# A change to a kernel

A Trainium2 kernel in raw Bass. Each change is traced through the code before it is run; then its result is given, and at the end why.

## The inputs

From the reference program:

~~~python
kernel_name = 'mk_xattn_ffn_d2_seqx_r4_9eacf6'
~~~

The reference program's inputs, by name, type and shape:

~~~text
x: float32 [8, 100, 256]
ctx_768: float32 [8, 361, 192]
mask_BxS2_bf1: bool [8, 361]
L0_xattn_Wq: float32 [256, 256]
L0_xattn_bq: float32 [256]
L0_xattn_Wk: float32 [192, 256]
L0_xattn_bk: float32 [256]
L0_xattn_Wv: float32 [192, 256]
L0_xattn_bv: float32 [256]
L0_xattn_Wo: float32 [256, 256]
L0_xattn_bo: float32 [256]
L0_ffn_Wg: float32 [256, 8]
L0_ffn_bg: float32 [8]
L0_ffn_W1: float32 [8, 256, 1024]
L0_ffn_b1: float32 [8, 1024]
L0_ffn_W2: float32 [8, 1024, 256]
L0_ffn_b2: float32 [8, 256]
L1_xattn_g_norm: float32 [256]
L1_xattn_Wq: float32 [256, 512]
L1_xattn_Wkv: float32 [192, 1024]
L1_xattn_null_kv: float32 [2, 64]
L1_xattn_q_scale: float32 [64]
L1_xattn_k_scale: float32 [64]
L1_xattn_Wo: float32 [512, 256]
L1_xattn_g_out: float32 [256]
L1_ffn_router_w: float32 [64, 256]
L1_ffn_e_bias: float32 [64]
L1_ffn_Wg: float32 [64, 256, 128]
L1_ffn_Wu: float32 [64, 256, 128]
L1_ffn_Wd: float32 [64, 128, 256]
L1_ffn_SWg: float32 [256, 256]
L1_ffn_SWu: float32 [256, 256]
L1_ffn_SWd: float32 [256, 256]
~~~

## The kernel

This version passes the check below. Parts that the changes do not touch are left out, as marked.

~~~python
import numpy as np
import concourse.bass as bass
from concourse import mybir
F32 = mybir.dt.float32
F32R = mybir.dt.float32r
I32 = mybir.dt.int32
U32 = mybir.dt.uint32
U8 = mybir.dt.uint8
ACT = mybir.ActivationFunctionType
ALU = mybir.AluOpType
AX = mybir.AxisListType
P = 128
B, NQ, D = 8, 100, 256
NKV, DC = 361, 192
DCC = DC // 2
DREST = DC - 128
FULL, TAIL = 2, NKV - 2 * P
EPS = 1e-5
# ... lines 19 to 22 left out
NPB = 4
SLOT_V = 3 * 512
def build(nc, a):
    sb = nc.alloc_sbuf_tensor
    sem = nc.alloc_semaphore
    psum = nc.alloc_psum_tensor("psum", [P, 8, 512], F32)
    x = sb("x", [NQ, B + 1, D], F32)
    ident = sb("ident", [P, P], F32)
    ones_row = sb("ones_row", [1, P], F32)
    eps_col = sb("eps_col", [P, 1], F32)
    stats = sb("stats", [NQ, B + 1, 6], F32)
    mv = sb("mv", [NQ, B, 2], F32)
    rstd = sb("rstd", [NQ, B], F32)
    std = sb("std", [NQ, B], F32)
# ... lines 37 to 42 left out
    qm_at = nc.sbuf_base
# ... lines 44 to 54 left out
    o_tok = sb("o_tok", [NQ, 512], F32)
# ... lines 56 to 61 left out
    CTX0 = B + 1
    xn = sb("xn", [NQ, D], F32)
    xnT = sb("xnT", [P, 2, NQ], F32)
# ... lines 65 to 116 left out
    top_weight = sb("top_weight", [NQ, B], F32)
# ... lines 118 to 129 left out
    HD1, SCALE1 = 64, 8.0
    FLT_MAX = float(np.finfo(np.float32).max)
    flat = lambda t: t[:, :, :].rearrange("p a b -> p (a b)")
    two = lambda v: v[:, 0:1024].rearrange("p (c n) -> p c n", c=2)
    wk1, wv1 = (two(vals_arena[:, 6 * SLOT_V + k * 1024:]) for k in range(2))
    wk1_high, wk1_low, wv1_high, wv1_low = (
        two(nc.alloc_sbuf_tensor_at(n, [P, 1024], F32R, offset=qm_at + 4 * 1024 * k)[:, :])
        for k, n in enumerate(("wk1_high", "wk1_low", "wv1_high", "wv1_low")))
    ctxT_full = nc.alloc_sbuf_tensor_at("ctxT_full", [P, 2, NKV], F32, offset=qm_at + 4 * 1024 * 4)
# ... lines 139 to 144 stand in the diff
    ctxT_high, ctxT_low = ([nc.alloc_sbuf_tensor_at(f"ctxT_{n}{p}", [P, 2, NKV], F32R, offset=at[p])
                            for p in range(2)] for n, at in (
        ("high", (ctxT_at, probs_at + 4 * (3 * D + 2 * (NKV + 3)))),
        ("low", (probs_at + 4 * 3 * D, probsT1_at))))
    mask_bias = [flat(ctx_nat[p])[0:NQ, 0:NKV + 1] for p in range(2)]
    wo1 = sb("wo1", [P, 4, D], F32)
    g_norm = sb("g_norm", [NQ, D], F32)
    g_out = sb("g_out", [NQ, D], F32)
    turn = sb("turn", [NQ, NPB], F32)
    pool_turn = sb("pool_turn", [1, 1], F32)
    flt_max = sb("flt_max", [NQ, 1], F32)
    mask_u8 = sb("mask_u8", [NQ, B + 1, NKV], U8)
    null_row = sb("null_row", [P, HD1], F32)
    null_col = sb("null_col", [P, 1], F32)
    null_ss = sb("null_ss", [P, 1], F32)
    q_scale_col = sb("q_scale_col", [P, 1], F32)
    k_scale_col = sb("k_scale_col", [P, 1], F32)
    q1_scale = sb("q1_scale", [P, 1], F32)
    key_ss = sb("key_ss", [P, 3, 8], F32)
    q_ss = sb("q_ss", [NQ, 8], F32)
    row_max = sb("row_max", [NQ, B], F32)
# ... lines 166 to 219 left out
    ln_stats, ln_std = sem("ln_stats"), sem("ln_std")
# ... lines 221 to 223 left out
    ctxT_in_psum, ctxT_ready = sem("ctxT_in_psum"), sem("ctxT_ready")
    xn_ready, xnT_in_psum, xnT_ready = sem("xn_ready"), sem("xnT_in_psum"), sem("xnT_ready")
# ... lines 226 to 244 left out
    y_gathered = [sem(f"y_gathered{p}") for p in range(2)]
    x2_added, x2_step = sem("x2_added"), sem("x2_step")
    w1x_high, w1x_split = sem("w1x_high"), sem("w1x_split")
    ctxT_split = sem("ctxT_split")
# ... lines 249 to 255 left out
    v1_in_psum = sem("v1_in_psum")
    v1_stored = sem("v1_stored")
    q1_in_psum = sem("q1_in_psum")
    k1_squared = sem("k1_squared")
    k1_ss = sem("k1_ss")
    k1_norm = sem("k1_norm")
    k1_inv = sem("k1_inv")
    k1_scaled = sem("k1_scaled")
    q1_squared = sem("q1_squared")
    q1_factor = sem("q1_factor")
    q1_ss = sem("q1_ss")
    q1_norm = sem("q1_norm")
    q1_inv = sem("q1_inv")
    q1_scaled = sem("q1_scaled")
    kT1_stored = sem("kT1_stored")
    kT1_in_psum = sem("kT1_in_psum")
    k1_in_psum = sem("k1_in_psum")
    qT1_stored = sem("qT1_stored")
    qT1_in_psum = sem("qT1_in_psum")
# ... lines 275 to 324 left out
    NK1 = NKV + 1
# ... lines 326 to 343 left out
            s.stats_ready = sem("L1_stats_ready")
    A1 = Attn1()
    ctxT_ps = psum[0:DCC, 0:2, 0:NKV]
    ctxT1_ps = psum[:, 0:2, 0:NKV]
    k_ps = psum[:, 2:4, 0:NKV]
    v_ps = psum[:, 4:6, :].rearrange("p a (t n) -> p (a t) n", t=2)
    xnT_ps = psum[:, 6, 0:2 * NQ].rearrange("p (c n) -> p c n", c=2)
# ... lines 351 to 357 stand in the diff
    o_ps = psum[:, 6, 0:4 * NQ].rearrange("p (g n) -> p g n", g=4)
    y_ps = psum[:, 7, :]
    rows = [P, P, TAIL]
    rows1 = [P, P, TAIL + 1]
    def sp_load0(sp):
        sp.dma_start(x[:, 1:B + 1, :], a["x"].rearrange("b q d -> q b d")).then_inc(x_loaded, 16)
        sp_ctx(sp, 0, 0)
# ... lines 365 to 374 left out
        for dst, src in (
            (wo0[:, :, :], a["L0_xattn_Wo"].rearrange("(c p) n -> p c n", p=P)),
            (bo0_rows, a["L0_xattn_bo"].rearrange("(o n) -> o n", o=1).broadcast_to([NQ, D])),
        ):
            sp.dma_start(dst, src).then_inc(wo0_loaded, 16)
    def sp_ctx(sp, b, p):
# ... lines 381 to 383 left out
        sp.dma_start(ctx_nat[p][0:TAIL, FULL, 0:DC], src[FULL * P:NKV, :]).then_inc(ctx_loaded[p], 16)
    def sp_ctx1(sp, b, p):
        sp_ctx(sp, b, p)
        src = a["ctx_768"][b][:, P:DC]
        sp.dma_start(ctx_nat[p][:, 0:FULL, DC:2 * P], src[0:FULL * P, :].rearrange("(t p) d -> p t d", p=P)
                     ).then_inc(ctx_loaded[p], 16)
        sp.dma_start(ctx_nat[p][0:TAIL, FULL, DC:2 * P], src[FULL * P:NKV, :]).then_inc(ctx_loaded[p], 16)
    def sp_project0(sp):
        with sp.Fori(1, B // 2) as i:
            for p in range(2):
                sp.wait_ge(ctxT_in_psum, 2 * i + p - 1)
                sp_ctx(sp, 2 * i + p, p)
        sp.wait_ge(ctxT_in_psum, B - 1)
        sp.sem_inc(ctx_loaded[0], 32)
    def pool_consts(pool):
        nc.gpsimd.memset(ident[:, :], 0.0).then_inc(consts_ready, 1)
        nc.gpsimd.memset(headmask[:, :], 1.0).then_inc(consts_ready, 1)
        nc.gpsimd.memset(eps_col[:, :], EPS).then_inc(consts_ready, 1)
# ... lines 402 to 422 left out
    def mark(ins):
        dve_steps[0] += 1
        ins.then_inc(dve_step, 1)
    def marked(dve):
        dve.wait_ge(dve_step, dve_steps[0])
    def step(dve, ins):
        mark(ins)
        marked(dve)
    def dve_ln_finish(dve, n_std):
        for b in range(B):
            nc.vector.bn_aggr(mv[:, b, :], stats[:, b + 1, :]).then_inc(ln_stats, 1)
        dve.wait_ge(ln_std, n_std)
        step(dve, nc.vector.reciprocal(rstd[:, :], std[:, :]))
    def act_std(act, k):
        act.wait_ge(ln_stats, B * (k + 1))
        act.wait_ge(consts_ready, N_FIRST)
        nc.scalar.activation(std[:, :], mv[:, :, 1], ACT.Sqrt, bias=eps_col[0:NQ, :]).then_inc(ln_std, 1)
    def dve_project0(dve):
        dve.wait_ge(consts_ready, N_HEADMASK)
        step(dve, nc.vector.tensor_reduce(parity[:, :], headmask[:, :].rearrange("p (i r) -> p r i", r=2), AX.X, ALU.max))
        nc.vector.tensor_scalar(parity[:, :], parity[:, :], SCALE0, None, ALU.mult).then_inc(parity_ready, 1)
# ... lines 444 to 498 left out
    def act_project0(act):
# ... lines 500 to 509 left out
        with act.Fori(0, B // 2) as i:
            for p in range(2):
                b = 2 * i + p
                act.wait_ge(k_in_psum, b + 1)
                for m in range(2):
                    nc.scalar.activation(A0.kT[:, m, bass.ds(b * NKV, NKV)], k_ps[:, m, :], ACT.Identity,
                                         bias=bk0[:, m:m + 1]).then_inc(k_stored, 1)
                take_ctx(b + 1, 1 - p)
                act.wait_ge(q_in_psum, b + 1)
                for m in range(2):
                    for r in range(2):
                        nc.scalar.activation(q0_all[:, r, m, bass.ds(b * NQ, NQ)], q_ps[:, m, :], ACT.Identity,
                                             bias=bq0m[:, r, m:m + 1], scale=parity[:, r:r + 1]).then_inc(q_stored, 1)
# ... lines 523 to 534 left out
    def pe_attend0(pe):
        def scores(m):
            if m > 0:
                pe.wait_ge(A0.clipped, 2 * m)
            b, c, heads = quad0(m)
            for strip, r in heads:
                at = slice(32 * strip, 32 * strip + 32)
# ... lines 542 to 553 left out
        def weighted(m):
            b, c, heads = quad0(m)
# ... lines 556 to 558 left out
            for t in range(3):
                for strip, r in heads:
                    h = head0(c, strip, r)
                    at = 32 * (h % 4)
# ... lines 563 to 600 left out
    def act_attend0(act):
        def exps(n):
            act.wait_ge(A0.clamped, 2 * n + 2)
            for hh in range(2):
                row = probs[:, n % NPB, hh, 0:NKV]
# ... lines 606 to 645 left out
    def dve_attend0(dve):
# ... lines 647 to 657 left out
        def normalise(b):
            dve.wait_ge(A0.tok_ready, b + 1)
            heads = y_ps[0:NQ, :].rearrange("q (h e) -> q h e", e=32)
# ... lines 661 to 665 left out
        def add(b):
# ... lines 667 to 733 left out
    def dve_gate(dve):
# ... lines 735 to 751 left out
        each = back.unsqueeze(1).broadcast_to([NQ, B, E0])
# ... lines 753 to 756 left out
        nc.vector.tensor_tensor(logits[:, :, :], logits[:, :, :], top, ALU.subtract).then_inc(g_centred, 1)
# ... lines 758 to 774 left out
        before = route_a[:, :].rearrange("p (b e k) -> p b e k", b=B, e=E0)
# ... lines 776 to 785 left out
    def act_gate(act):
        act.wait_ge(ln_stats, 2 * B)
        nc.scalar.activation(std[:, B - 1:B], mv[:, B - 1:B, 1], ACT.Sqrt, bias=eps_col[0:NQ, :]).then_inc(ln_std, 1)
        for k in range(B // 2):
            act.wait_ge(xnT_in_psum, B + 2 * k + 2)
            nc.scalar.activation(xnT0[:, :, 2 * k * NQ:2 * (k + 1) * NQ].rearrange("p c (b n) -> p b c n", b=2),
                                 xnT_all_ps[k], ACT.Copy).then_inc(xnT_ready, 2)
        act.wait_ge(g_centred, 1)
        nc.scalar.activation(logits[:, :, :], logits[:, :, :], ACT.Exp).then_inc(g_exp, 1)
    def pe_gate(pe):
        pe.wait_ge(gate_loaded, 32)
        pe.wait_ge(A0.added, B)
        for b in range(B):
            pe.wait_ge(xn_ready, B + b + 1)
# ... lines 800 to 802 left out
            last.then_inc(xnT_in_psum, 1)
        for b in range(B):
            pe.wait_ge(xnT_ready, B + 2 * (b // 2) + 2)
# ... lines 806 to 812 left out
    def pool_dispatch(pool):
        pool.wait_ge(slots_ready, 2)
        pool.wait_ge(xn_ready, 2 * B)
        pool.wait_ge(xs_cleared, 32)
        for b in range(B):
            nc.gpsimd.indirect_dma_start(
                out=xs_dram, out_offset=bass.IndirectOffsetOnAxis(ap=slot[:, b:b + 1], axis=0),
                in_=xn_all[:, b, :], in_offset=None).then_inc(xs_scattered, 16)
    def split_ctx1(pool, n, p):
        pool.wait_ge(ctxT_ready, n)
        nc.gpsimd.tensor_tensor(ctxT_low[p][:, :, :], ctxT_full[:, :, :], ctxT_high[p][:, :, :].bitcast(F32), ALU.subtract
                                ).then_inc(ctxT_split, 1)
    def pool_project1(pool):
        pool.wait_ge(ys_stored, 16 * all_blocks(pool) + 16)
        nc.gpsimd.tensor_tensor(pool_turn[:, :], ones_row[0:1, 0:1], ones_row[0:1, 0:1], ALU.mult)
        def gather(b):
            nc.gpsimd.indirect_dma_start(
                out=y_tok[:, b % 2, :], out_offset=None, in_=ys_dram,
                in_offset=bass.IndirectOffsetOnAxis(ap=slot[:, b:b + 1], axis=0)).then_inc(y_gathered[b % 2], 16)
# ... lines 832 to 838 stand in the diff
    def all_blocks(e):
        return e.value_load(per_expert_i[0:1, 2, E0 - 1:E0], min_val=E0, max_val=NBLK)
    def each_block(e, run):
        def within(n):
            return nc.s_assert_within(n, 0, NBLK - 1, skip_runtime_bounds_check_because=
                                      "all experts take NBLK blocks at most")
        e.wait_ge(slots_ready, 1)
        with e.Fori(0, E0 // 2) as i:
            for p in range(2):
                blocks = e.value_load(per_expert_i[0:1, 0, bass.ds(2 * i + p, 1)], min_val=1, max_val=MAXB)
                first = e.value_load(per_expert_i[0:1, 1, bass.ds(2 * i + p, 1)], min_val=0, max_val=NBLK - 1)
                run(first, i, p, True)
                with e.If(blocks > 1):
                    run(within(first + 1), i, p, False)
                    with e.If(blocks > 2):
                        with e.Fori(2, MAXB) as k:
                            with e.If(blocks > k):
                                run(within(first + k), i, p, False)
    def sp_experts(sp):
# ... lines 858 to 865 left out
        def block(n, i, p, first):
# ... lines 867 to 872 left out
            sp.dma_start(ys_dram[bass.ds(n * P, P), :], ys_rows).then_inc(ys_stored, 16)
# ... lines 874 to 876 left out
    def transpose_ctx1(pe, p, loaded):
        pe.wait_ge(ctx_loaded[p], 32 * (B // 2 + 1 - p) + 2 * loaded)
        for t in range(3):
            cols = slice(t * P, t * P + rows[t])
            nc.tensor.transpose(ctxT1_ps[:, 0, cols], ctx_nat[p][0:rows[t], t, 0:P], ident[0:rows[t], 0:rows[t]])
            last = nc.tensor.transpose(ctxT1_ps[:, 1, cols], ctx_nat[p][0:rows[t], t, P:2 * P], ident[0:rows[t], 0:rows[t]])
        last.then_inc(ctxT_in_psum, 1)
    def pe_experts(pe):
# ... lines 885 to 912 left out
        pe.wait_ge(ctxT_split, 1)
        pe.sem_inc(ys_ready, 1)
        pe.wait_ge(biases_loaded, 32)
        nc.tensor.transpose(b1_ps, b1_rows[:, :], ident[0:E0 * HC, 0:E0 * HC]).then_inc(b1_in_psum, 1)
        take_rows(0)
        each_block(pe, block)
    def take_ctx1(act, n, p, first=False):
        act.wait_ge(ctxT_in_psum, n)
        if not first:
            act.wait_ge(ctxT_split, n - 1 - CTX0)
        nc.scalar.activation(ctxT_full[:, :, :], ctxT1_ps, ACT.Copy)
        nc.scalar.activation(ctxT_high[p][:, :, :], ctxT1_ps, ACT.Copy).then_inc(ctxT_ready, 1)
    def act_experts(act):
        def load_rows(n):
            act.dma_start(xs_rows, xs_dram[bass.ds(n * P, P), :]).then_inc(xs_loaded, 16)
        def block(n, i, p, first):
            if first:
                act.wait_ge(b1_ready, 2 * i + p + 2)
            for half in range(2):
                act.wait_ge(hidden_in_psum, 2 * n + half + 1)
                for m in range(4 * half, 4 * half + 4):
                    last = nc.scalar.activation(hT[:, m, :], hid_ps[half][:, m % 4, :], ACT.Silu,
                                                bias=b1_col[p][:, m:m + 1])
# ... lines 936 to 944 left out
    def dve_experts(dve):
# ... lines 946 to 948 left out
        def block(n, i, p, first):
            take_rows(n + 1)
            if first:
                nc.vector.tensor_copy(b1_col[1 - p], b1_all[:, bass.ds(2 * i + p + 1, 1), :]).then_inc(b1_ready, 1)
            dve.wait_ge(ys_in_psum, n + 1)
            dve.wait_ge(ys_stored, 16 * n + 16)
            nc.vector.tensor_tensor(ys_rows, ys_ps, b2_all[:, bass.ds(2 * i + p, 1), :].rearrange("p e d -> p (e d)"),
                                    ALU.add).then_inc(ys_ready, 1)
# ... lines 957 to 962 left out
        dve.sem_inc(ys_stored, 16)
        take_rows(0)
        each_block(dve, block)
        nc.vector.memset(turn[:, 0:1], 0.0).then_inc(experts_taken, 1)
# ... lines 967 to 986 left out
    def sp_load1_weights(sp):
        sp.wait_ge(A0.added, B)
        for p in range(2):
            sp_ctx1(sp, p, p)
        for w, at in ((wk1, 0), (wv1, 512)):
            src = a["L1_xattn_Wkv"][:, at:at + 512]
            sp.dma_start(w[:, 0, :], src[0:P, :]).then_inc(w1x_loaded, 16)
            for k in range(2):
                sp.dma_start(w[k * DREST:(k + 1) * DREST, 1, :], src[P:DC, :]).then_inc(w1x_loaded, 16)
        sp.dma_start(wq1, a["L1_xattn_Wq"].rearrange("(c p) n -> p c n", p=P)).then_inc(w1x_loaded, 16)
    def sp_project1(sp):
        sp.wait_ge(ys_stored, 16 * all_blocks(sp) + 16)
        sp.wait_ge(w1x_split, 2)
        for h in range(8):
            sp.dma_start(v_all[TAIL:TAIL + 1, :, FULL, h * HD1:(h + 1) * HD1],
                         a["L1_xattn_null_kv"][1:2, :].unsqueeze(1).broadcast_to([1, B, HD1])).then_inc(null_v_stored, 16)
        with sp.Fori(1, B // 2) as i:
# ... lines 1004 to 1011 stand in the diff
        pool.wait_ge(consts_ready, N_CONSTS + N_MOE_CONSTS + 2)
        pool.wait_ge(const1_loaded, 16 * N_CONST1)
        nc.gpsimd.memset(flt_max[:, :], FLT_MAX).then_inc(mask_null, 1)
# ... lines 1015 to 1021 stand in the diff
        nc.scalar.activation(mask_bias[p][:, 0:NKV], mask_u8[:, b, :], ACT.Identity, bias=flt_max[:, 0:1],
                             scale=-FLT_MAX).then_inc(mask_ready, 1)
    def act_split_weights1(act):
        act.wait_ge(w1x_loaded, 16 * 7)
        nc.scalar.activation(wk1_high, wk1, ACT.Copy).then_inc(w1x_high, 1)
        nc.scalar.activation(wv1_high, wv1, ACT.Copy).then_inc(w1x_high, 1)
    def pool_split_weights1(pool):
        for k, (w, high, low) in enumerate(((wk1, wk1_high, wk1_low), (wv1, wv1_high, wv1_low))):
            pool.wait_ge(w1x_high, k + 1)
            nc.gpsimd.tensor_tensor(low, w, high.bitcast(F32), ALU.subtract).then_inc(w1x_split, 1)
    def dve_project1(dve):
        total = all_blocks(dve)
# ... lines 1034 to 1196 stand in the diff
        def scores(n):
            if n >= 2:
                pe.wait_ge(A1.max_ready, n - 1)
            b, s = n // PAIRS1, n % PAIRS1
            for hh in range(2):
                at = slice(HD1 * hh, HD1 * hh + HD1)
                last = nc.tensor.matmul(score_ps[n % 2][0:NQ, hh, 0:NK1], A1.qT[at, s, b * NQ:(b + 1) * NQ],
                                        A1.kT[at, s, b * NK1:(b + 1) * NK1], start=True, stop=True)
            last.then_inc(A1.scores_ready, 1)
        def transposes(n):
            pe.wait_ge(A1.exp_done, n + 1)
            for t in range(3):
                for hh in range(2):
                    last = nc.tensor.transpose(pT_ps[0:rows1[t], t, hh * NQ:(hh + 1) * NQ],
                                               probs[:, n % NPB, hh, t * P:t * P + rows1[t]], ident[0:NQ, 0:NQ])
            last.then_inc(A1.transposed, 1)
        def weighted(n):
# ... lines 1214 to 1217 left out
            for t in range(3):
                for hh in range(2):
                    at = slice(HD1 * hh, HD1 * hh + HD1)
# ... lines 1221 to 1257 left out
    def act_attend1(act):
        def exps(n):
# ... lines 1260 to 1263 left out
            for hh in range(2):
                row = probs[:, n % NPB, hh, 0:NK1]
# ... lines 1266 to 1273 left out
        def finish_take(b):
            act.wait_ge(A1.attended, b + 1)
            nc.scalar.activation(oT[:, :, :], o_ps, ACT.Copy).then_inc(A1.out_taken, 1)
# ... lines 1277 to 1355 left out
    def x_aggregate1(half):
        for b in half:
            nc.vector.bn_aggr(mv[:, b, :], stats[:, b + 1, :]).then_inc(ln_stats, 1)
    def dve_before_last1(dve):
        dve.wait_ge(A1.stats_ready, B - 1)
        for b in range(B - 1):
            nc.vector.bn_aggr(mv[:, b, :], stats[:, b + 1, :]).then_inc(ln_stats, 1)
        dve.wait_ge(ln_stats, 4 * B - 1)
        for b in HALVES[0]:
            centre1(b)
    def dve_while_projecting1(dve):
        for b in range(B // 2, B - 1):
            centre1(b)
        dve.wait_ge(ln_std, N_STD1 + 1)
# ... lines 1370 to 1373 left out
    def act_std_before_last1(act):
        act.wait_ge(ln_stats, 4 * B - 1)
        nc.scalar.activation(std[:, 0:B - 1], mv[:, 0:B - 1, 1], ACT.Sqrt, bias=eps_col[0:NQ, :]).then_inc(ln_std, 1)
    def dve_add1(dve):
        dve.wait_ge(A1.stats_ready, B)
        nc.vector.bn_aggr(mv[:, B - 1, :], stats[:, B, :]).then_inc(ln_stats, 1)
# ... lines 1380 to 1382 left out
        dve.wait_ge(ln_stats, 4 * B)
        centre1(B - 1)
        marked(dve)
        dve.wait_ge(ln_std, N_STD1 + 2)
# ... lines 1387 to 1394 left out
        for k, half in enumerate(HALVES):
            dve.wait_ge(ln_std, N_STD1 + 3 + k)
            cols = slice(half[0], half[-1] + 1)
            step(dve, nc.vector.reciprocal(rstd[:, cols], std[:, cols]))
            for b in half:
                nc.vector.tensor_scalar(z_all[:, b + 1, :], x[:, b + 1, :], mv[:, b, 0:1], rstd[:, b:b + 1], ALU.subtract,
                                        ALU.mult).then_inc(xn_ready, 1)
    def act_add1(act):
        act.wait_ge(ln_stats, 4 * B)
        nc.scalar.activation(std[:, B - 1:B], mv[:, B - 1:B, 1], ACT.Sqrt, bias=eps_col[0:NQ, :]).then_inc(ln_std, 1)
        for k in range(2):
            cols = slice(k * B // 2, (k + 1) * B // 2)
            act.wait_ge(ln_stats, 4 * B + (k + 1) * B // 2)
            nc.scalar.activation(std[:, cols], mv[:, cols, 1], ACT.Sqrt, bias=eps_col[0:NQ, :]).then_inc(ln_std, 1)
    gu_ps = [psum[:, k, 0:HT] for k in range(4)]
    yT_ps = [psum[:, 4 + k, 0:HT] for k in range(4)]
    coefT_ps = [psum[0:E1, 5, 0:5 * NQ], psum[0:E1, 6, 0:(B - 5) * NQ]]
    r_logits_ps = psum[0:NQ, 4, :].rearrange("q (b e) -> q b e", b=B)
    r_wT_ps = psum[:, 6, 0:2 * E1].rearrange("p (c e) -> p c e", c=2)
    r_count_ps = psum[0:E1, 7, 0:1]
    r_before_ps = psum[0:E1, 7, 8:9]
    r_total_ps = psum[0:E1, 7, 16:17]
    r_list_ps = psum[0:1, 7, 64:64 + E1]
    sh_y_ps = [psum[0:NQ, k, :].rearrange("q (b d) -> q b d", b=2) for k in range(4)]
    def pool_consts_ffn1(pool):
        nc.gpsimd.iota(iota64[:, :], [[1, E1]], base=0, channel_multiplier=0, allow_small_or_imprecise_dtypes=True
                       ).then_inc(consts_ready, 1)
        nc.gpsimd.iota(e_col[:, :], [[1, 1]], base=0, channel_multiplier=1, allow_small_or_imprecise_dtypes=True
# ... lines 1423 to 1429 stand in the diff
        for dst, name in ((swg, "SWg"), (swu, "SWu"), (swd, "SWd")):
            sp.dma_start(dst, a["L1_ffn_" + name].rearrange("(c p) n -> p c n", p=P)).then_inc(sh_loaded, 16)
    def sp_experts1(sp):
        def load(i, p):
            n = 2 * i + p
            e = sp.value_load(expert_list[0:1, bass.ds(n, 1)], min_val=0, max_val=E1 - 1)
            sp.wait_ge(we_split, 4 * i + p + 3)
            for at, name in ((0, "Wg"), (2 * H1, "Wu")):
                sp.dma_start(we[p][:, at:at + 2 * H1].rearrange("q (c h) -> q c h", c=2),
                             a["L1_ffn_" + name].rearrange("e (c q) h -> q (e c) h", q=P)[
                                 :, bass.ds(2 * e, 2), :]).then_inc(we_loaded[p], 16)
            sp.dma_start(we[p][:, WGU:WALL], a["L1_ffn_Wd"].rearrange("e q d -> (e q) d")[
                bass.ds(e * H1, H1), :]).then_inc(we_loaded[p], 16)
        def load_coef(i, p):
            e = sp.value_load(expert_list[0:1, bass.ds(2 * i + p, 1)], min_val=0, max_val=E1 - 1)
            sp.wait_ge(coef_used, 4 * i + 2 * p + 2)
            sp.dma_start(coef_rows[p], coefT_dram[bass.ds(e, 1), :].broadcast_to([P, B * NQ])
# ... lines 1447 to 1460 left out
    def pe_gate1(pe):
# ... lines 1462 to 1467 left out
        for b in range(B):
            pe.wait_ge(xn_ready, 3 * B + b + 1)
# ... lines 1470 to 1472 left out
            last.then_inc(xnT_in_psum, 1)
        for b in range(B):
            pe.wait_ge(xnT_ready, 3 * B + 2 * (b // 2) + 2)
# ... lines 1476 to 1479 left out
    def pe_shared(pe):
        pe.wait_ge(sh_loaded, 48)
        pe.wait_ge(xnT_ready, 4 * B)
# ... lines 1483 to 1497 left out
        for b in range(B):
# ... lines 1499 to 1506 left out
            if b == 5:
                pe.wait_ge(route_step, 5)
                for bb in range(B):
                    at = bb % 5 * NQ
                    last = nc.tensor.transpose(coefT_ps[bb // 5][:, at:at + NQ], coef[:, bb, :], ident[0:NQ, 0:NQ])
                last.then_inc(route_sums, 1)
    def act_shared(act):
        act.wait_ge(r_wT_in_psum, 1)
        nc.scalar.activation(routerT, r_wT_ps, ACT.Copy).then_inc(r_wT_ready, 1)
        for k in range(B // 2):
            act.wait_ge(xnT_in_psum, 3 * B + 2 * k + 2)
            nc.scalar.activation(xnT_all[:, :, 2 * k * NQ:2 * (k + 1) * NQ].rearrange("p c (b n) -> p b c n", b=2),
                                 xnT_all_ps[k], ACT.Copy).then_inc(xnT_ready, 2)
        act.wait_ge(xnT_ready, 4 * B)
        nc.scalar.activation(xT_high, xnT_all, ACT.Copy).then_inc(x_high_ready, 1)
# ... lines 1522 to 1534 left out
        for k, cols in enumerate((slice(0, 5 * NQ), slice(5 * NQ, B * NQ))):
# ... lines 1536 to 1548 left out
    def dve_route1(dve):
# ... lines 1550 to 1556 left out
        high, low = grid(0, 4), grid(1, 4)
        nc.vector.tensor_tensor(high, eights[:, :, 0:4], eights[:, :, 4:8], ALU.max)
        step(dve, nc.vector.tensor_tensor(low, eights[:, :, 0:4], eights[:, :, 4:8], ALU.min))
        for n, to in ((2, 2), (1, 0)):
# ... lines 1561 to 1566 left out
            high, low = top, second
# ... lines 1568 to 1607 left out
    def pe_experts1(pe):
# ... lines 1609 to 1616 left out
        def gate_up(i, p):
            n = 2 * i + p
            pe.wait_ge(we_split, 4 * i + p + 1 + 4)
            for half in range(2):
                tok = slice(half * HT, (half + 1) * HT)
                pe.wait_ge(h1_full, 2 * n + half + 1)
                for k in range(2):
                    for c in range(2):
                        col = slice((2 * k + c) * H1, (2 * k + c + 1) * H1)
                        ps = gu_ps[2 * half + k]
# ... lines 1627 to 1630 left out
        def down(i, p):
            n = 2 * i + p
            pe.wait_ge(we_split, 4 * i + 2 + p + 1 + 4)
            for half in range(2):
                pe.wait_ge(h1_ready, 2 * n + half + 1 + 2)
                tok = slice(half * HT, (half + 1) * HT)
                for c in range(2):
                    col = slice(WGU + c * P, WGU + (c + 1) * P)
                    ps = yT_ps[2 * half + c]
# ... lines 1640 to 1730 left out
    def dve_experts1(dve):
# ... lines 1732 to 1743 left out
        for k in range(4):
            dve.wait_ge(sh_y_in_psum, k + 1)
            two = x[:, 2 * k + 1:2 * k + 3, :]
            nc.vector.tensor_tensor(two, two, sh_y_ps[k], ALU.add).then_inc(sh_added, 1)
        dve.wait_ge(sh_added, 4)
        dve.wait_ge(route_step, 4)
        dve.sem_inc(h1_full, 2)
        dve.sem_inc(coef_used, 4)
# ... lines 1752 to 1759 left out
        for k in range(4):
            dve.wait_ge(out_in_psum, k + 1)
            two = x[:, 2 * k + 1:2 * k + 3, :]
            nc.vector.tensor_tensor(two, two, sh_y_ps[k], ALU.add).then_inc(x_final, 1)
    with nc.Block() as block:
# ... lines 1765 to 1820 left out
        def _(pe):
            pe_project0(pe)
            pe.wait_ge(q_stored, 4 * B)
            pe.wait_ge(k_stored, 2 * B)
            pe.wait_ge(v_stored, 2 * B)
            pe.wait_ge(consts_ready, N_CONSTS)
            pe.wait_ge(wo0_loaded, 32)
            pe_attend0(pe)
# ... lines 1829 to 1840 stand in the diff
            pe_experts1(pe)
_INS = ["x", "ctx_768", "mask_BxS2_bf1", "L0_xattn_Wq", "L0_xattn_bq", "L0_xattn_Wk", "L0_xattn_bk", "L0_xattn_Wv",
        "L0_xattn_bv", "L0_xattn_Wo", "L0_xattn_bo", "L0_ffn_Wg", "L0_ffn_bg", "L0_ffn_W1", "L0_ffn_b1", "L0_ffn_W2",
        "L0_ffn_b2", "L1_xattn_g_norm", "L1_xattn_Wq", "L1_xattn_Wkv", "L1_xattn_null_kv", "L1_xattn_q_scale",
        "L1_xattn_k_scale", "L1_xattn_Wo", "L1_xattn_g_out", "L1_ffn_router_w", "L1_ffn_e_bias", "L1_ffn_Wg",
        "L1_ffn_Wu", "L1_ffn_Wd", "L1_ffn_SWg", "L1_ffn_SWu", "L1_ffn_SWd"]
# ... lines 1847 to 1862 left out
~~~

## The check

Each version is built for the chip and then run in the instruction-level simulator with its race detector on. The run must end, and the outputs must be finite and agree with the reference within bounds. A version can fail by a data race, a semaphore race, a deadlock, NaN or inf, wrong values, a read of memory that it has not written, or a refusal by the build. The simulator fills memory that was never written with NaN and refuses most reads of bytes that still belong to an earlier tile. The race detector takes semaphore waits and drains, with what follows from them, as order. Queue order serves between TensorE's matmuls and transposes, except in the row-tile case below; on another engine it does not order a compute instruction's write after an earlier compute instruction's read, whatever the distance. It also counts as data races, when nothing orders them, two engines on one PSUM bank and 32-partition quadrant, reads included; two matmuls from different row tiles of one tiling mode into one bank and quadrant; and two Pool instructions in which different Q7 cores both read or both write the same 16 partitions, the cores being counted from each operand's start partition. A wait on an engine's compute instruction covers its earlier compute instructions. Most reads of SBUF or PSUM bytes last written under another tensor's name are refused, padding included.

## Change 1, to the kernel above

~~~diff
--- before.py
+++ after.py
@@ -139,6 +139,8 @@
     wq1 = two(early[:, :])
     k_tok_full = early[:, 1024:2048].rearrange("p (t n) -> p t n", t=2)
     k_tok = [k_tok_full[:, 0, :], k_tok_full[:, 1, :], flat(probsT[0])[:, 0:512]]
+    k_sq_full = nc.alloc_sbuf_tensor_at("k_sq_full", [P, 2, 512], F32, offset=qm_at + 4 * (1024 * 4 + 2 * (NKV + 3)))[:, :, :]
+    k_sq_tail = sb("k_sq_tail", [P, 512], F32)[:, :]
     probs_row = probs[:, :, :, :].rearrange("q a b n -> q (a b n)")
     y_tok = probs_row[:, 0:2 * D].rearrange("q (p d) -> q p d", p=2)
     y_row = probs_row[:, 2 * D:3 * D]
@@ -351,7 +353,8 @@
     q_ps = psum[:, 7, 0:2 * NQ].rearrange("p (c n) -> p c n", c=2)
     xnT1_ps = psum[:, 7, 0:2 * NQ].rearrange("p (c n) -> p c n", c=2)
     k1_ps = psum[:, 2:5, :]
-    v1_ps = [psum[:, k, :] for k in (5, 6, 5)]
+    v1_ps = [psum[:, k, :] for k in (6, 5, 6)]
+    kT1_ps = [psum[:, k, :] for k in (5, 6, 5)]
     q1_ps = psum[:, 7, :]
     score_ps = [psum[:, 2 * k:2 * k + 2, :] for k in range(2)]
     pT_ps = psum[:, 4:6, :].rearrange("p a (t n) -> p (a t) n", t=2)[:, 0:3, 0:2 * NQ]
@@ -832,7 +835,8 @@
         gather(0)
         gather(1)
         for b in range(B):
-            split_ctx1(pool, CTX0 + b + 2, (b + 1) % 2)
+            if b + 1 < B:
+                split_ctx1(pool, CTX0 + b + 2, (b + 1) % 2)
             if b + 2 < B:
                 pool.wait_ge(x2_added, b + 1)
                 gather(b + 2)
@@ -1004,8 +1008,6 @@
             for p in range(2):
                 sp.wait_ge(ctxT_in_psum, CTX0 + 2 * i + p - 1)
                 sp_ctx1(sp, 2 * i + p, p)
-        sp.wait_ge(ctxT_in_psum, CTX0 + B - 1)
-        sp_ctx1(sp, 0, 0)
     def pool_consts1(pool):
         nc.gpsimd.memset(q1_scale[:, :], -SCALE1).then_inc(consts_ready, 1)
         nc.gpsimd.memset(key_ss[:, :, :], 1.0).then_inc(consts_ready, 1)
@@ -1015,7 +1017,7 @@
         nc.gpsimd.tensor_scalar(q1_scale[:, :], q1_scale[:, :], q_scale_col[:, 0:1], k_scale_col[:, 0:1], ALU.mult,
                                 ALU.mult).then_inc(consts_ready, 1)
     def pool_mask_clear(pool):
-        pool.wait_ge(ctxT_in_psum, CTX0 + B + 1)
+        pool.wait_ge(ctxT_in_psum, CTX0 + B)
         for p in range(2):
             nc.gpsimd.memset(mask_bias[p][:, NKV:NKV + 1], 0.0).then_inc(mask_null, 1)
     def act_mask_bias(act, b, p):
@@ -1034,163 +1036,229 @@
         dve.wait_ge(ys_stored, 16 * total + 16)
         dve.wait_ge(xs_loaded, 16 * total + 32)
         dve.wait_ge(null_norm, 2)
-        mark(nc.vector.tensor_scalar(null_ss[:, :], null_ss[:, :], 1e-12, None, ALU.max))
-        marked(dve)
-        mark(nc.vector.reciprocal(null_ss[:, :], null_ss[:, :]))
-        marked(dve)
-        mark(nc.vector.tensor_tensor(null_col[:, :], null_col[:, :], null_ss[:, :], ALU.mult))
-        marked(dve)
+        step(dve, nc.vector.tensor_scalar(null_ss[:, :], null_ss[:, :], 1e-12, None, ALU.max))
+        step(dve, nc.vector.reciprocal(null_ss[:, :], null_ss[:, :]))
+        step(dve, nc.vector.tensor_tensor(null_col[:, :], null_col[:, :], null_ss[:, :], ALU.mult))
         nc.vector.tensor_copy(
             A1.kT.rearrange("p c (b n) -> p c b n", n=NK1)[:, :, :, NKV],
             null_col[:, :].unsqueeze(2).broadcast_to([P, 4, B])).then_inc(null_k_stored, 1)
         dve.wait_ge(const1_loaded, 16 * N_CONST1)
-        def invert(ss, norm, b, ready):
+        heads = lambda v: v.rearrange("p (h e) -> p h e", e=HD1)
+        mean = mv[:, 0, 0:1]
+        def normalised_x(b):
+            row = x[:, b + 1, :]
+            dve.wait_ge(y_gathered[b % 2], 16 * (b // 2) + 16)
+            nc.vector.scalar_tensor_tensor(row, y_tok[:, b % 2, :], top_weight[:, b:b + 1], row, ALU.mult, ALU.add
+                                           ).then_inc(x2_added, 1)
+            dve.wait_ge(x2_added, b + 1)
+            nc.vector.bn_stats(stats[:, 0, :], row).then_inc(x2_step, 1)
+            nc.vector.tensor_reduce(row_max[:, 0:1], row, AX.X, ALU.max).then_inc(x2_step, 1)
+            dve.wait_ge(x2_step, X2_STEPS * b + 1)
+            nc.vector.bn_aggr(mv[:, 0, :], stats[:, 0, :]).then_inc(x2_step, 1)
+            dve.wait_ge(x2_step, X2_STEPS * b + 3)
+            nc.vector.tensor_scalar(row_max[:, 0:1], row_max[:, 0:1], mean, None, ALU.subtract).then_inc(x2_step, 1)
+            dve.wait_ge(xnT_in_psum, 2 * B + b)
+            nc.vector.scalar_tensor_tensor(xn[:, :], row, mean, g_norm[:, :], ALU.subtract, ALU.mult
+                                           ).then_inc(xn_ready, 1)
+            dve.wait_ge(x2_step, X2_STEPS * b + 4)
+            nc.vector.tensor_tensor(row_max[:, 0:1], row_max[:, 0:1], row_max[:, 0:1], ALU.mult).then_inc(ln_stats, 1)
+        def x_factor(b):
+            dve.wait_ge(ln_std, 3 + b + 1)
+            nc.vector.reciprocal(rstd[:, 0:1], std[:, 0:1]).then_inc(q1_factor, 1)
+        def invert(ss, norm, b, ready, each):
             dve.wait_ge(norm, b + 1)
             nc.vector.tensor_scalar(ss, ss, 1e-12, None, ALU.max).then_inc(ready, 1)
-            dve.wait_ge(ready, 2 * b + 1)
+            dve.wait_ge(ready, each * b + 1)
             nc.vector.reciprocal(ss, ss).then_inc(ready, 1)
-            dve.wait_ge(ready, 2 * b + 2)
-        heads = lambda v: v.rearrange("p (h e) -> p h e", e=HD1)
-        with dve.Fori(0, B // 2) as i:
-            for p in range(2):
-                b = 2 * i + p
-                count = [0]
-                def chain(ins, wait=True):
-                    count[0] += 1
-                    ins.then_inc(x2_step, 1)
-                    if wait:
-                        dve.wait_ge(x2_step, X2_STEPS * b + count[0])
-                mean = mv[:, 0, 0:1]
-                dve.wait_ge(y_gathered[p], 16 * i + 16)
-                chain(nc.vector.scalar_tensor_tensor(y_row, y_tok[:, p, :], top_weight[:, bass.ds(b, 1)], x[:, b + 1, :],
-                                                     ALU.mult, ALU.add))
-                chain(nc.vector.tensor_reduce(row_max[:, 0:1], y_row, AX.X, ALU.max), wait=False)
-                chain(nc.vector.bn_stats(stats[:, 0, :], y_row), wait=False)
-                nc.vector.tensor_copy(x[:, b + 1, :], y_row).then_inc(x2_added, 1)
-                dve.wait_ge(x2_step, X2_STEPS * b + count[0])
-                chain(nc.vector.memset(turn[:, 0:1], 0.0), wait=False)
-                chain(nc.vector.bn_aggr(mv[:, 0, :], stats[:, 0, :]))
-                dve.wait_ge(xnT_in_psum, 2 * B + b)
-                nc.vector.scalar_tensor_tensor(xn[:, :], y_row, mean, g_norm[:, :], ALU.subtract, ALU.mult
-                                               ).then_inc(xn_ready, 1)
-                chain(nc.vector.tensor_scalar(row_max[:, 0:1], row_max[:, 0:1], mean, None, ALU.subtract))
-                nc.vector.tensor_tensor(row_max[:, 0:1], row_max[:, 0:1], row_max[:, 0:1], ALU.mult).then_inc(ln_stats, 1)
-                dve.wait_ge(xnT_in_psum, 2 * B + b + 1)
-                nc.vector.tensor_copy(xnT[:, :, :], xnT1_ps).then_inc(xnT_ready, 1)
-                dve.wait_ge(ln_std, 3 + b + 1)
-                nc.vector.reciprocal(rstd[:, 0:1], std[:, 0:1]).then_inc(q1_factor, 1)
-                dve.wait_ge(k1_squared, 2 * b + 1)
-                nc.vector.tensor_reduce(key_ss[:, 0:FULL, :], k_tok_full.rearrange("p t (h e) -> p t h e", e=HD1),
-                                        AX.X, ALU.add).then_inc(k1_ss, 1)
-                dve.wait_ge(k1_squared, 2 * b + 2)
-                nc.vector.tensor_reduce(key_ss[0:TAIL, FULL, :], heads(k_tok[FULL][0:TAIL, :]), AX.X, ALU.add
-                                        ).then_inc(k1_ss, 1)
-                invert(key_ss[:, :, :], k1_norm, b, k1_inv)
-                each = key_ss[:, :, :].unsqueeze(3).broadcast_to([P, 3, 8, HD1])
-                for t in range(3):
-                    nc.vector.tensor_tensor(heads(k_tok[t][0:rows[t], :]), heads(k1_ps[0:rows[t], t, :]),
-                                            each[0:rows[t], t], ALU.mult).then_inc(k1_scaled, 1)
-                dve.wait_ge(q1_squared, b + 1)
-                nc.vector.tensor_reduce(q_ss[:, :], heads(o_tok[:, :]), AX.X, ALU.add).then_inc(q1_ss, 1)
-                invert(q_ss[:, :], q1_norm, b, q1_inv)
-                chain(nc.vector.tensor_scalar(q_ss[:, :], q_ss[:, :], rstd[:, 0:1], None, ALU.mult))
-                nc.vector.tensor_tensor(heads(o_tok[:, :]), heads(q1_ps[0:NQ, :]),
-                                        q_ss[:, :].unsqueeze(2).broadcast_to([NQ, 8, HD1]), ALU.mult
-                                        ).then_inc(q1_scaled, 1)
-    X2_STEPS = 7
+            dve.wait_ge(ready, each * b + 2)
+        def scale_keys(b):
+            dve.wait_ge(k1_squared, 2 * b + 1)
+            nc.vector.tensor_reduce(key_ss[:, 0:FULL, :], k_sq_full.rearrange("p t (h e) -> p t h e", e=HD1),
+                                    AX.X, ALU.add).then_inc(k1_ss, 1)
+            dve.wait_ge(k1_squared, 2 * b + 2)
+            nc.vector.tensor_reduce(key_ss[0:TAIL, FULL, :], heads(k_sq_tail[0:TAIL, :]), AX.X, ALU.add
+                                    ).then_inc(k1_ss, 1)
+            invert(key_ss[:, :, :], k1_norm, b, k1_inv, 2)
+            each = key_ss[:, :, :].unsqueeze(3).broadcast_to([P, 3, 8, HD1])
+            for t in range(3):
+                if b > 0:
+                    dve.wait_ge(kT1_in_psum, 3 * (b - 1) + t + 1)
+                nc.vector.tensor_tensor(heads(k_tok[t][0:rows[t], :]), heads(k1_ps[0:rows[t], t, :]),
+                                        each[0:rows[t], t], ALU.mult).then_inc(k1_scaled, 1)
+        def scale_queries(b):
+            dve.wait_ge(q1_squared, b + 1)
+            nc.vector.tensor_reduce(q_ss[:, :], heads(o_tok[:, :]), AX.X, ALU.add).then_inc(q1_ss, 1)
+            invert(q_ss[:, :], q1_norm, b, q1_inv, 3)
+            nc.vector.tensor_scalar(q_ss[:, :], q_ss[:, :], rstd[:, 0:1], None, ALU.mult).then_inc(q1_inv, 1)
+            dve.wait_ge(q1_inv, 3 * b + 3)
+            nc.vector.tensor_tensor(heads(o_tok[:, :]), heads(q1_ps[0:NQ, :]),
+                                    q_ss[:, :].unsqueeze(2).broadcast_to([NQ, 8, HD1]), ALU.mult
+                                    ).then_inc(q1_scaled, 1)
+        normalised_x(0)
+        for b in range(B):
+            scale_keys(b)
+            if b == 0:
+                x_factor(0)
+            dve.wait_ge(xnT_in_psum, 2 * B + b + 1)
+            nc.vector.tensor_copy(xnT[:, :, :], xnT1_ps).then_inc(xnT_ready, 1)
+            if b + 1 < B:
+                normalised_x(b + 1)
+            scale_queries(b)
+            if b + 1 < B:
+                x_factor(b + 1)
+    X2_STEPS = 4
     def pe_project1(pe):
         def first_rows(p, ps, t, high, low):
             cols = slice(t * P, t * P + rows[t])
             nc.tensor.matmul(ps, ctxT_high[p][:, 0, cols], high[:, 0, :], start=True, stop=False)
             nc.tensor.matmul(ps, ctxT_high[p][:, 0, cols], low[:, 0, :], start=False, stop=False)
             nc.tensor.matmul(ps, ctxT_low[p][:, 0, cols], high[:, 0, :], start=False, stop=False)
-        def rest_rows(p, tiles, high, low):
-            for x_part, w_part in ((ctxT_high[p], high), (ctxT_high[p], low), (ctxT_low[p], high)):
-                for k, (ps, t) in enumerate(tiles):
-                    at = slice(k * DREST, (k + 1) * DREST)
-                    last = nc.tensor.matmul(ps, x_part[at, 1, t * P:t * P + rows[t]], w_part[at, 1, :],
-                                            start=False, stop=(x_part is ctxT_low[p]))
+            nc.tensor.matmul(ps, ctxT_high[p][:, 1, cols], low[:, 1, :], start=False, stop=False)
+        def rest_rows(p, tiles, high):
+            for k, (ps, t) in enumerate(tiles):
+                at = slice(k * DREST, (k + 1) * DREST)
+                last = nc.tensor.matmul(ps, ctxT_low[p][at, 1, t * P:t * P + rows[t]], high[at, 1, :],
+                                        start=False, stop=True)
             return last
-        pe.wait_ge(w1x_split, 2)
-        with pe.Fori(0, B // 2) as i:
-            for p in range(2):
-                b = 2 * i + p
-                pe.wait_ge(ctxT_split, b + 1)
-                keys = [(k1_ps[0:rows[t], t, :], t) for t in range(3)]
-                for ps, t in keys:
-                    pe.wait_ge(kT1_stored, 3 * b + t + 1)
-                    first_rows(p, ps, t, wk1_high, wk1_low)
-                    if t == 1:
-                        rest_rows(p, keys[0:2], wk1_high, wk1_low)
-                rest_rows(p, keys[2:3], wk1_high, wk1_low).then_inc(k1_in_psum, 1)
+        def keys(b):
+            tiles = [(k1_ps[0:rows[t], t, :], t) for t in range(3)]
+            for ps, t in tiles:
+                if b > 0:
+                    pe.wait_ge(k1_scaled, 3 * (b - 1) + t + 1)
+                first_rows(b % 2, ps, t, wk1_high, wk1_low)
+                if t == 1:
+                    rest_rows(b % 2, tiles[0:2], wk1_high).then_inc(k1_in_psum, 1)
+            rest_rows(b % 2, tiles[2:3], wk1_high).then_inc(k1_in_psum, 1)
+        def key_transposes(b, t):
+            pe.wait_ge(k1_scaled, 3 * b + t + 1)
+            if t < FULL:
+                pe.wait_ge(v1_stored, 3 * b + t + 2)
+            else:
+                pe.wait_ge(kT1_stored, 3 * b + 1)
+            for c in range(4):
+                last = nc.tensor.transpose(kT1_ps[t][:, c * P:c * P + rows[t]],
+                                           k_tok[t][0:rows[t], c * P:(c + 1) * P], ident[0:rows[t], 0:rows[t]])
+            last.then_inc(kT1_in_psum, 1)
+        def query_transposes(b):
+            pe.wait_ge(q1_scaled, b + 1)
+            for c in range(4):
+                last = nc.tensor.transpose(q1_ps[:, c * NQ:(c + 1) * NQ], o_tok[:, c * P:(c + 1) * P],
+                                           ident[0:NQ, 0:NQ])
+            last.then_inc(qT1_in_psum, 1)
+        def x_transposes(b):
+            pe.wait_ge(xn_ready, 2 * B + b + 1)
+            if b > 0:
+                pe.wait_ge(qT1_stored, b)
+            for c in range(2):
+                last = nc.tensor.transpose(xnT1_ps[:, c, :], xn[:, c * P:(c + 1) * P], ident[0:NQ, 0:NQ])
+            last.then_inc(xnT_in_psum, 1)
+        def queries(b):
+            pe.wait_ge(xnT_ready, 2 * B + b + 1)
+            for c in range(2):
+                last = nc.tensor.matmul(q1_ps[0:NQ, :], xnT[:, c, :], wq1[:, c, :], start=(c == 0), stop=(c == 1))
+            last.then_inc(q1_in_psum, 1)
+        def values(b, part):
+            tiles = [(v1_ps[t][0:rows[t], :], t) for t in range(3)]
+            if part == 0:
+                for k in range(FULL):
+                    if b > 0:
+                        pe.wait_ge(kT1_stored, 3 * (b - 1) + 2 + k)
+                    first_rows(b % 2, *tiles[k], wv1_high, wv1_low)
+            elif part == 1:
+                rest_rows(b % 2, tiles[0:2], wv1_high).then_inc(v1_in_psum, 2)
+            else:
+                pe.wait_ge(v1_stored, 3 * b + 1)
+                first_rows(b % 2, *tiles[2], wv1_high, wv1_low)
+                rest_rows(b % 2, tiles[2:3], wv1_high).then_inc(v1_in_psum, 1)
+        pe.wait_ge(w1x_split, 4)
+        for b in range(B):
+            pe.wait_ge(ctxT_split, b + 1)
+            keys(b)
+            if b == 0:
                 pe.wait_ge(experts_taken, 1)
-                transpose_ctx1(pe, 1 - p, 32 * i + 32 * (p + 1))
-                values = [(v1_ps[t][0:rows[t], :], t) for t in range(3)]
-                first_rows(p, *values[0], wv1_high, wv1_low)
-                pe.wait_ge(xn_ready, 2 * B + b + 1)
-                pe.wait_ge(qT1_stored, b + 1)
-                for c in range(2):
-                    last = nc.tensor.transpose(xnT1_ps[:, c, :], xn[:, c * P:(c + 1) * P], ident[0:NQ, 0:NQ])
-                last.then_inc(xnT_in_psum, 1)
-                pe.wait_ge(xnT_ready, 2 * B + b + 1)
-                for c in range(2):
-                    last = nc.tensor.matmul(q1_ps[0:NQ, :], xnT[:, c, :], wq1[:, c, :], start=(c == 0), stop=(c == 1))
-                last.then_inc(q1_in_psum, 1)
-                first_rows(p, *values[1], wv1_high, wv1_low)
-                rest_rows(p, values[0:2], wv1_high, wv1_low).then_inc(v1_in_psum, 2)
-                pe.wait_ge(v1_stored, 3 * b + 1)
-                first_rows(p, *values[2], wv1_high, wv1_low)
-                rest_rows(p, values[2:3], wv1_high, wv1_low).then_inc(v1_in_psum, 1)
-                for t in range(3):
-                    pe.wait_ge(k1_scaled, 3 * b + t + 1)
-                    for c in range(4):
-                        last = nc.tensor.transpose(k1_ps[:, t, c * P:c * P + rows[t]],
-                                                   k_tok[t][0:rows[t], c * P:(c + 1) * P], ident[0:rows[t], 0:rows[t]])
-                    last.then_inc(kT1_in_psum, 1)
-                pe.wait_ge(q1_scaled, b + 1)
-                for c in range(4):
-                    last = nc.tensor.transpose(q1_ps[:, c * NQ:(c + 1) * NQ], o_tok[:, c * P:(c + 1) * P],
-                                               ident[0:NQ, 0:NQ])
-                last.then_inc(qT1_in_psum, 1)
+                transpose_ctx1(pe, 1, 32)
+                values(0, 0)
+                values(0, 1)
+                values(0, 2)
+                x_transposes(0)
+                queries(0)
+                continue
+            key_transposes(b - 1, 0)
+            key_transposes(b - 1, 1)
+            query_transposes(b - 1)
+            if b + 1 < B:
+                transpose_ctx1(pe, (b + 1) % 2, 32 * ((b + 1) // 2 + 1))
+            key_transposes(b - 1, 2)
+            values(b, 0)
+            x_transposes(b)
+            values(b, 1)
+            queries(b)
+            values(b, 2)
+        key_transposes(B - 1, 0)
+        key_transposes(B - 1, 1)
+        query_transposes(B - 1)
+        key_transposes(B - 1, 2)
     def act_project1(act):
         def keep_v(b, t):
             act.wait_ge(v1_in_psum, 3 * b + t + 1)
             nc.scalar.activation(v_all[0:rows[t], b, t, :], v1_ps[t][0:rows[t], :], ACT.Copy).then_inc(v1_stored, 1)
+        def keep_keys(b, t):
+            act.wait_ge(kT1_in_psum, 3 * b + t + 1)
+            nc.scalar.activation(A1.kT[:, :, b * NK1 + t * P:b * NK1 + t * P + rows[t]],
+                                 kT1_ps[t].rearrange("p (c n) -> p c n", c=4)[:, :, 0:rows[t]], ACT.Copy
+                                 ).then_inc(kT1_stored, 1)
+        def keep_queries(b):
+            act.wait_ge(qT1_in_psum, b + 1)
+            nc.scalar.activation(A1.qT[:, :, b * NQ:(b + 1) * NQ],
+                                 q1_ps[:, 0:4 * NQ].rearrange("p (c n) -> p c n", c=4), ACT.Copy,
+                                 scale=q1_scale[:, 0:1]).then_inc(qT1_stored, 1)
+        def x_std(b):
+            act.wait_ge(ln_stats, 2 * B + b + 1)
+            nc.scalar.activation(std[:, 0:1], row_max[:, 0:1], ACT.Sqrt, bias=mv[:, 0, 1:2], scale=EPS).then_inc(ln_std, 1)
+        for k, (w, low) in enumerate(((wk1, wk1_low), (wv1, wv1_low))):
+            act.wait_ge(w1x_split, 2)
+            nc.scalar.activation(low[DREST:P, 1, :], w[DREST:P, 1, :], ACT.Copy).then_inc(w1x_split, 1)
         act.wait_ge(const1_loaded, 16 * N_CONST1)
         act.wait_ge(consts_ready, N_CONSTS + N_MOE_CONSTS + 3)
-        act.sem_inc(kT1_stored, 3)
-        act.sem_inc(qT1_stored, 1)
         nc.scalar.activation(null_row[:, :], null_row[:, :], ACT.Square, accum_out=null_ss[:, :]).then_inc(null_norm, 1)
         act.wait_ge(null_norm, 1)
         nc.scalar.activation(null_ss[:, :], null_ss[:, :], ACT.Sqrt).then_inc(null_norm, 1)
-        with act.Fori(0, B // 2) as i:
-            for p in range(2):
-                b = 2 * i + p
-                act.wait_ge(ln_stats, 2 * B + b + 1)
-                nc.scalar.activation(std[:, 0:1], row_max[:, 0:1], ACT.Sqrt, bias=mv[:, 0, 1:2], scale=EPS).then_inc(ln_std, 1)
-                act.wait_ge(k1_in_psum, b + 1)
-                nc.scalar.activation(k_tok_full, k1_ps[:, 0:FULL, :], ACT.Square).then_inc(k1_squared, 1)
-                nc.scalar.activation(k_tok[FULL][0:TAIL, :], k1_ps[0:TAIL, FULL, :], ACT.Square).then_inc(k1_squared, 1)
-                take_ctx1(act, CTX0 + b + 2, 1 - p)
-                keep_v(b, 0)
-                act.wait_ge(k1_ss, 2 * b + 2)
-                nc.scalar.activation(key_ss[:, :, :], key_ss[:, :, :], ACT.Sqrt).then_inc(k1_norm, 1)
-                act.wait_ge(q1_in_psum, b + 1)
-                act.wait_ge(q1_factor, b + 1)
-                nc.scalar.activation(o_tok[:, :], q1_ps[0:NQ, :], ACT.Square, scale=rstd[:, 0:1]).then_inc(q1_squared, 1)
-                keep_v(b, 1)
-                act.wait_ge(q1_ss, b + 1)
-                nc.scalar.activation(q_ss[:, :], q_ss[:, :], ACT.Sqrt).then_inc(q1_norm, 1)
+        for b in range(B):
+            act.wait_ge(k1_in_psum, 2 * b + 1)
+            if b > 0:
+                act.wait_ge(k1_ss, 2 * b)
+            nc.scalar.activation(k_sq_full, k1_ps[:, 0:FULL, :], ACT.Square).then_inc(k1_squared, 1)
+            act.wait_ge(k1_in_psum, 2 * b + 2)
+            nc.scalar.activation(k_sq_tail[0:TAIL, :], k1_ps[0:TAIL, FULL, :], ACT.Square).then_inc(k1_squared, 1)
+            if b > 0:
+                keep_keys(b - 1, 0)
+                keep_keys(b - 1, 1)
+            act.wait_ge(k1_ss, 2 * b + 2)
+            nc.scalar.activation(key_ss[:, :, :], key_ss[:, :, :], ACT.Sqrt).then_inc(k1_norm, 1)
+            if b > 0:
+                keep_queries(b - 1)
+                keep_keys(b - 1, 2)
+            if b + 1 < B:
+                take_ctx1(act, CTX0 + b + 2, (b + 1) % 2)
+            if b == 0:
+                x_std(0)
+            keep_v(b, 0)
+            keep_v(b, 1)
+            if b == 0:
                 keep_v(b, 2)
-                for t in range(3):
-                    act.wait_ge(kT1_in_psum, 3 * b + t + 1)
-                    nc.scalar.activation(A1.kT[:, :, bass.ds(b * NK1 + t * P, rows[t])],
-                                         k1_ps[:, t, :].rearrange("p (c n) -> p c n", c=4)[:, :, 0:rows[t]], ACT.Copy
-                                         ).then_inc(kT1_stored, 1)
-                act.wait_ge(qT1_in_psum, b + 1)
-                nc.scalar.activation(A1.qT[:, :, bass.ds(b * NQ, NQ)],
-                                     q1_ps[:, 0:4 * NQ].rearrange("p (c n) -> p c n", c=4), ACT.Copy,
-                                     scale=q1_scale[:, 0:1]).then_inc(qT1_stored, 1)
+            act.wait_ge(q1_in_psum, b + 1)
+            act.wait_ge(q1_factor, b + 1)
+            nc.scalar.activation(o_tok[:, :], q1_ps[0:NQ, :], ACT.Square, scale=rstd[:, 0:1]).then_inc(q1_squared, 1)
+            if b + 1 < B:
+                x_std(b + 1)
+            act.wait_ge(q1_ss, b + 1)
+            nc.scalar.activation(q_ss[:, :], q_ss[:, :], ACT.Sqrt).then_inc(q1_norm, 1)
+            if b > 0:
+                keep_v(b, 2)
+        keep_keys(B - 1, 0)
+        keep_keys(B - 1, 1)
+        keep_queries(B - 1)
+        keep_keys(B - 1, 2)
     PAIRS1 = 4
     N1 = B * PAIRS1
     def pe_attend1(pe):
@@ -1423,7 +1491,7 @@
                        ).then_inc(consts_ready, 1)
     def sp_load_ffn1(sp):
         sp.wait_ge(v1_stored, 3 * B)
-        sp.wait_ge(ctxT_split, B + 1)
+        sp.wait_ge(ctxT_split, B)
         sp.dma_start(router_rows, a["L1_ffn_router_w"]).then_inc(router_loaded, 16)
         sp.dma_start(e_bias[:, :], a["L1_ffn_e_bias"].rearrange("(o e) -> o e", o=1).broadcast_to([NQ, E1])
                      ).then_inc(router_loaded, 16)
@@ -1829,12 +1897,11 @@
             pe_gate(pe)
             pe_experts(pe)
             pe_project1(pe)
-            pe.wait_ge(qT1_stored, B + 1)
-            pe.wait_ge(kT1_stored, 3 * B + 3)
+            pe.wait_ge(qT1_stored, B)
+            pe.wait_ge(kT1_stored, 3 * B)
             pe.wait_ge(v1_stored, 3 * B)
             pe.wait_ge(null_k_stored, 1)
             pe.wait_ge(null_v_stored, 16 * 8)
-            pe.wait_ge(ctxT_split, B + 1)
             pe_attend1(pe)
             pe_gate1(pe)
             pe_shared(pe)
~~~

### Trace

1. The hunks in order.
 - Buffers: `k_sq_full` (1024 words at `qm_at` word 4824) and `k_sq_tail` (2 KiB) added.
 - PSUM: `v1_ps` moves to banks 6, 5, 6; `kT1_ps` takes 5, 6, 5.
 - Pool: seven splits in the loop instead of eight.
 - SP: the wrap-around reload of batch 0 goes; `pool_mask_clear` waits CTX0+B.
 - DVE, PE and ACT projection: unrolled and reordered, `X2_STEPS` 7 to 4; `kT1_stored`/`qT1_stored` lose their credits; `w1x_split` reaches 4.
 - `sp_load_ffn1` and the PE tail: lower counts.

2. New memory. `ctxT_full` takes words 4096 to 4818 from `qm_at`; `k_sq_full` runs 4824 to 5848, so these two do not overlap. What else lies above 4824 is in left-out lines. Each Square writes the ranges that the DVE reduces afterwards under the same names. The total SBUF sum cannot be formed.

3. Weights. Rows 64 to 127 of chunk 1 repeat rows 0 to 63, in `ctx_nat[..., DC:2*P]` and in the `w[k * DREST:...]` loads. ACT replaces `low[DREST:P, 1, :]` with a rounded `w`. The new K=128 matmul `ctxT_high[:, 1] x low[:, 1]` therefore adds high·low from the lower rows and high·high from the upper; `rest_rows` adds low·high. All three products remain.

4. Does ACT race Pool on `low`? It waits `w1x_split` 2, both Pool subtracts; its own increments come only after that, so 2 has one meaning for ACT and SP. PE waits 4. SP may meanwhile write `v_all[TAIL, :, FULL]`. If `v_all` holds one batch per `SLOT_V` in the arena, that is words 10240 to 10752 and 11776 to 12288; ACT reads 9728 to 10240 and 10752 to 11264. These are disjoint. `keep_v(6)` is behind PE's wait for 4.

5. Removed credits. `keys(0)` used to wait for `act.sem_inc(kT1_stored, 3)`, which also held PE off until ACT reached the projection. Now `pe.wait_ge(w1x_split, 4)` depends on two ACT instructions in `act_project1`, and a wait on a compute instruction covers the engine's earlier compute instructions. Banks 5 to 7 are touched only after `experts_taken`. Order is retained.

6. Context counts. Batch k raises `ctxT_in_psum` to CTX0+k+1, from `take_ctx1(CTX0 + b + 2)` for batch b+1. `transpose_ctx1` gets 32, 64, 64, 96 for b=0 to 3, as the old formula gave. Batch 7 reaches CTX0+8, the new mask wait. `ctxT_split` ends at 8, which PE reads at b=7 and SP uses. Reuse of `ctxT_high[p]` for b+1 follows PE's transposes, queued after the last matmul of b-1; Pool follows through `ctxT_ready`.

7. First trip, b=0. DVE runs `normalised_x(0)`, then waits `k1_squared` 1 and 2; ACT squares after `k1_in_psum` 1 and 2. `k1_ss` 2 releases the Sqrt, `k1_norm` 1 the inversion. ACT takes batch 1, runs `x_std(0)` (its `ln_stats` already given), then stores v0 and v1. PE's `values(0, 2)` needs `v1_stored` 1, available. DVE's `x_factor(0)` then copies xnT, PE projects q, and ACT squares with `q1_factor` 1. `x_std(1)` needs `normalised_x(1)`, which precedes `scale_queries(0)`. No cycle.

8. Trip b=1. PE: `keys(1)` waits `k1_scaled` 1 to 3; key transposes 0 and 1 need `v1_stored` 2 and 3, then bank 5 again needs `kT1_stored` 1. Can that block DVE, whose third scaling waits `kT1_in_psum` 3? ACT stores key tiles 0 and 1 before it waits `k1_ss` 4, so PE proceeds. `values(1, 0)` waits `kT1_stored` 2 and 3 for banks 6 and 5. ACT stores `keep_queries(0)` and tile 2 before `keep_v(1, 0)`. `queries(1)` precedes `values(1, 2)`, and ACT waits for the query before `keep_v(1, 2)`: the orders agree. The middle trips repeat this with 3 added, and 2 for `k1_ss`.

9. Last trip. At b=7 there is no context transpose and no `normalised_x(8)`. The tail needs `k1_scaled` 22 to 24 and `v1_stored` 23 and 24; tile 2 needs `kT1_stored` 22, given by `keep_keys(7, 0)`. Final waits of 8, 24 and 24 match the increments.

10. DVE write after DVE read on `key_ss`. `k1_squared` 2b+1 can come while tile 2 of b-1 is still being scaled, since PE's first `k1_in_psum` follows only `k1_scaled` 3(b-1)+2. Is the old factor overwritten? The first reduction writes columns 0 and 1 of the tile axis; tile 2 reads column 2. The second waits `k1_squared` 2b+2, hence `k1_in_psum` 2b+2, hence `k1_scaled` 3(b-1)+3. The gap falls exactly outside the overlap.

11. Other small buffers.
 - `k_sq_full` and `k_sq_tail` are rewritten after `k1_ss` 2b.
 - `k_tok[t]` is rewritten after `kT1_in_psum` 3(b-1)+t+1.
 - `row_max` and `mv` wait through `ln_std` in `x_factor(b)` before `normalised_x(b+1)`; the `mean` read for xn is behind `xnT_in_psum` 2B+b+1.
 - `std` is rewritten after `q1_factor` b+1.
 - `rstd` is rewritten after `q1_inv` 3b+3.
 - `q_ss` and `o_tok` go round through `q1_scaled`, PE and `q1_in_psum`.
 - `x2_step`: bn_stats 1, max 2, bn_aggr 3, subtract 4; waits at 4b+1, 4b+3 and 4b+4 fit.
 - Pool's gather of b+2 waits `x2_added` b+1, after the last read of that `y_tok` half.

12. PSUM. The Trainium skill's PSUM page names any two engines on one bank and quadrant as a collision, reads included. ACT squares banks 2 and 3 while DVE may still read bank 4: different banks. Bank 4's Square waits for the refill, which waits for the scaling. On bank 7 the steps form one chain: xn transposes, xnT copy, query, Square, scaling, query transposes, store.

13. Row tiles. The same page warns that different row tiles must not write one bank at once. `rest_rows` puts rows 0 to 63 in banks 2, 4 and 6, rows 64 to 127 in 3 and 5; no bank takes both halves here. Transposes use 100 to 128 rows. Each accumulating bank has one open group, started by `first_rows`; xn and query groups do not enter it.

14. After the projection, `sp_load_ffn1` starts at `v1_stored` 24 and `ctxT_split` 8. By then PE has finished `values(7, 2)`, behind `queries(7)`, and ACT has passed `k1_ss` 16, so reads of weights, `wq1` and the squares are over. Its hidden destinations cannot all be matched, nor can other hidden uses of the lowered semaphores.

15. Weighing: no printed line breaks. The riskiest new access is the reduction into `key_ss` beside the late tile-2 scaling, closed by `pe.wait_ge(k1_scaled, 3 * (b - 1) + t + 1)` through `k1_in_psum`. The unseen bytes beyond `ctxT_full` are the main residue. The forecast is a pass.

Verdict before the run: it passes the check (chance of passing: 80 in 100).

### Result

The version passed the check.

## Why change 1 passed

A near version failed with a data race:

~~~text
RaceCondition: Single-core race (core 0)
READ(ctx_nat0) without proper synchronization with prior op WRITE(ctx_nat0) that updates ctx_loaded0 to 240, but this READ only waited on ctx_loaded0 >= 224. The prior op is SDMA packets on HWDGE queue of SP (qSPDynamicHW) engines 0,1,2,3,4,5,6,7,8,9,10,11,12,13,14,15 (#93 on engine 0).
[cut]
~~~

From that version to this one:

~~~diff
--- before.py
+++ after.py
@@ -1188,5 +1188,5 @@
             query_transposes(b - 1)
             if b + 1 < B:
-                transpose_ctx1(pe, (b + 1) % 2, 32 * ((b + 1) // 2) + (32 if b % 2 == 0 else 0))
+                transpose_ctx1(pe, (b + 1) % 2, 32 * ((b + 1) // 2 + 1))
             key_transposes(b - 1, 2)
             values(b, 0)
~~~

The near version broke at PE's read of a context buffer that SP is refilling. In `transpose_ctx1` the guard is `pe.wait_ge(ctx_loaded[p], 32 * (B // 2 + 1 - p) + 2 * loaded)`. For buffer 0 the base is 160: four layer-0 loads of 32 plus `sp.sem_inc(ctx_loaded[0], 32)`. Each layer-1 load adds 64, two increments of 16 in `sp_ctx1` and, as the message's counts suggest, two in `sp_ctx`. Batch 0 is therefore complete at 224, batch 2 at 288, batch 4 at 352.

The passing call, `transpose_ctx1(pe, (b + 1) % 2, 32 * ((b + 1) // 2 + 1))`, gives `loaded` 64 at b=1 and waits for 288. The near version's expression gave 32 there, a wait for 224, which batch 0 alone satisfies. Its message shows that READ of `ctx_nat0` against a write that raises `ctx_loaded0` to 240, the first DMA of the next load. At even b both expressions agree, so only odd b, buffer 0, was one load short.

The rule is the DMA page's: a wait must cover the full increment of the DMA whose data is read. The deciding count comes from the code and the message. The removed call `32 * i + 32 * (p + 1)` gave the same values as the passing one.

On a chip. No chip run of this version is shown, and a pass in the simulator leaves that open.

The trace in hindsight. Step 6 decided it: "`transpose_ctx1` gets 32, 64, 64, 96 for b=0 to 3" recounts correctly, and the near version would have given 32 at b=1 and 64 at b=3. The step compared arguments with the old formula and never formed 192, 288, 256 and 352, nor counted the DMAs of one load, one of which lies in left-out lines of `sp_ctx`. Step 10 has a false premise: before trip b, ACT has waited in trip b-1 for `q1_ss` b, a DVE reduction queued behind the tile-2 scaling of b-1, and a wait on a compute instruction covers the engine's earlier compute instructions. So `k1_squared` 2b+1 cannot come while that tile is still being scaled. For the same reason DVE cannot still be reading bank 4 when ACT squares banks 2 and 3, as step 12 says it may, and the access that step 15 calls the riskiest was already ordered. The conclusions of steps 10 and 12 hold without that premise.

The pass settles, for the checker, the doubts left in steps 2 and 14: bytes shared with `k_sq_full`, the space sum, hidden destinations behind `sp_load_ffn1` and hidden uses of the lowered semaphores. Step 4 assumed the layout of `v_all`.

To carry over. When a loop with alternating buffers is unrolled and its prefetch waits are rewritten, compute the semaphore value for one odd and one even batch, and compare it with the count after all DMAs of exactly that batch's load.
